# Two transformer layers with biased and linear attention, FP4 and expert FFNs

A Trainium2 kernel in raw Bass, and a series of changes to it. Each change is traced through the code, then its result is given.

The kernel runs a batch of images through two transformer layers as a software pipeline of slots, with 64 slots between the starts of successive images and up to four images in flight. The vector, scalar and tensor engines walk the same `plan.slots()` and call the steps whose table place equals `p`. PSUM is split into two score banks, two turn banks, one bank for `PV`, two gate banks and one for `Y`. `Schedule` numbers each use of the score, turn and gate banks by the images; the engine that reads a bank first waits for the ticket number plus one on `s_ps`, `t_ps` or `g_ps`, and the engine that reads it last raises a taken semaphore. All order between engines, and most of the order between dependent instructions of one engine, comes from semaphore waits written by hand.

## The inputs

The reference program's inputs, by name, type and shape:

~~~text
L0_attn_x: float32 [16, 512, 128]
L0_attn_Wq: float32 [128, 128]
L0_attn_Wk: float32 [128, 128]
L0_attn_Wv: float32 [128, 128]
L0_attn_Wo: float32 [128, 128]
L0_attn_biases: float32 [16, 65]
L0_attn_tau: float32 [16]
L0_ffn_w_gate: float32 [352, 128]
L0_ffn_w_up: float32 [352, 128]
L0_ffn_w_down: float32 [128, 352]
L1_attn_w_qkv: float32 [128, 384]
L1_attn_w_out: float32 [128, 128]
L1_ffn_gate_w: float32 [4, 128]
L1_ffn_eg: float32 [4, 344, 128]
L1_ffn_eu: float32 [4, 344, 128]
L1_ffn_ed: float32 [4, 128, 344]
L1_ffn_sg: float32 [344, 128]
L1_ffn_su: float32 [344, 128]
L1_ffn_sd: float32 [128, 344]
~~~

## The kernel

This version passes the check below. Parts that the changes do not touch are left out, as marked.

~~~python
from contextlib import ExitStack
import numpy as np
import concourse.bass as bass
from concourse import mybir
from concourse.alu_op_type import AluOpType as ALU
ACT = mybir.ActivationFunctionType
AX_X = mybir.AxisListType.X
F32 = mybir.dt.float32
F16 = mybir.dt.float16
I32 = mybir.dt.int32
P = 128
L = 512
T = L // P
D = 128
H = 16
HD = D // H
R = 32
HG = P // R
G = H // HG
WINDOW = 64
MASKED = -1.0e30
NO_MIN = 3.0e38
NV = HD + 1
VW = H * NV + R - NV
I0 = 352
I1 = 344
E = 4
NE = E + 1
# ... lines 29 to 31 left out
BX = T * D // FP4
NT = I0 // FP4
BH = T * I0 // FP4
BW = (6 * D + I0) // FP4
HALF_STEP = 1.5 * 2.0 ** 22
EPS = 1e-5
SC = float(HD) ** -0.25
NQKV1 = 3 * D + E
STEPS = [(g, i) for g in range(G) for i in range(T)]
NS = len(STEPS)
SLOTS = NS * HG
BLOCKS_TO = [sum(i + 1 for _, i in STEPS[:n]) for n in range(NS + 1)]
NBLK = BLOCKS_TO[NS]
RING_AT = [0, 512, 1536, 3072]
NPB = 4
NLIN = 5
ATT = SLOTS
L1 = 2 * SLOTS
TURN_X, FUTURE_X, QKV0, TURN_XQ = 5, 7, 7, 11
GATE0 = (12, 14, 16, 18)
STACK0 = (27, 45, 59, 73)
HID_AMAX, HID_STEP, HID_SCALED = [p + 3 for p in GATE0], 22, (38, 39, 40, 41)
HID_MAGIC, HID_ADD, HID_SUB, HID_MUL = (54, 56, 58, 60), (56, 58, 60, 62), (57, 59, 61, 63), (64, 66, 68, 70)
TURN_H, FUTURE_V, FUTURE_Y = (ATT + 11, ATT + 13, ATT + 13, ATT + 15), ATT + 57, ATT + 59
WO, WO_LAST, ADD_X1 = (L1 + 6, L1 + 8, L1 + 9, L1 + 11), L1 + 12, L1 + 14
TURN_X1, QKV1 = L1 + 19, L1 + 20
KV, TURN_Q32 = (L1 + 29, L1 + 29, L1 + 31), L1 + 29
STACK1 = (L1 + 31, L1 + 35, L1 + 41, L1 + 47)
LIN = [L1 + (33, 35, 39, 41, 43, 45, 49, 51)[v // 2] for v in range(H)]
INTRA = (L1 + 37, L1 + 42, L1 + 46, L1 + 53)
TOT, TURN_O1 = (L1 + 55, L1 + 57, L1 + 59, L1 + 61), L1 + 63
ROUTER = L1 + 30
GATE1 = [L1 + 25 + 5 * u // 2 for u in range(3 * NE)]
DOWN1 = [GATE1[3 * e + 2] + 4 for e in range(NE)]
TURNS = (("x", (TURN_X,)), ("xq", (TURN_XQ,)), ("stack0", STACK0), ("hid", TURN_H), ("xn1", (TURN_X1,)),
         ("stack1", STACK1), ("q32", (TURN_Q32,)), ("intra", INTRA), ("o1", (TURN_O1,)))
EXTRAS = (("fx", (FUTURE_X,)), ("fv", (FUTURE_V,)), ("fy", (FUTURE_Y,)), ("kv", KV), ("lin", LIN), ("tot", TOT))
def at(table, p):
    return [(name, k) for name, places in table for k, place in enumerate(places) if place == p]
class Signal:
    def __init__(self, sem, per):
        self.sem, self.per = sem, per
    def at(self, b, k):
        return b * self.per + k
class Schedule:
    def __init__(self, nb):
        self.nb = nb
        self.turn, self.score, self.g_ps, self.g_taken = {}, {}, {}, {}
        self.units, taken = [], [0, 0]
        def gate_ticket(key, k):
            self.g_ps[key], self.g_taken[key] = len(self.g_ps), taken[k]
            taken[k] += 1
        for f, s in self.slots():
            if self.has(f) and s % 2 == 0:
                self.score["score", f, s] = len(self.score)
                self.score["score", f, s + 1] = len(self.score)
            for blk in self.blocks(f, s):
                self.turn[("probs",) + blk] = len(self.turn)
            for b, p in self.beside(f, s):
                for name, k in at(EXTRAS, p):
                    self.score[name, b, k] = len(self.score)
                for name, k in at(TURNS, p):
                    self.turn[name, b, k] = len(self.turn)
                for layer, p0 in enumerate((QKV0, QKV1)):
                    if 0 <= p - p0 < T:
                        gate_ticket(("qkv", layer, b, p - p0), (p - p0) % 2)
                for layer, places in enumerate((GATE0, GATE1)):
                    if p in places:
                        self.units.append((layer, b, places.index(p)))
                        gate_ticket(("gate", layer, b, places.index(p)), 0)
                    if p - 1 in places:
                        gate_ticket(("up", layer, b, places.index(p - 1)), 1)
        self.unit = {key: n for n, key in enumerate(self.units)}
    def has(self, b):
        return 0 <= b < self.nb
    def slots(self):
        for f in range(-1, self.nb + 2):
            for s in range(SLOTS if f <= self.nb else 8):
                yield f, s
    def beside(self, f, s):
        return [(b, SLOTS * (f - b + 1) + s) for b in range(f - 2, f + 2) if self.has(b)]
    def blocks(self, f, s):
        b, m = divmod(NS * f + s // HG - 2, NS)
        if s % 2 or not self.has(b):
            return []
        return [(b, m, k) for k in (s % HG, s % HG + 1) if k <= STEPS[m][1]]
    def blocks_before(self, f, s):
        return self.blocks(f, s - 3) if s >= 3 else self.blocks(f - 1, SLOTS + s - 3)
def build(nc, x, wq, wk, wv, wo, wo_pad, bias, tau, tau_col_in, wg, wu, wd, wqkv1, wout1, eg, eu, ed,
          cos, sin, ident, tri, inv_row, inv_col, head_mask, head_of, suffix, sel, lower, out):
    NB = x.shape[0]
    plan = Schedule(NB)
    has = plan.has
    with ExitStack() as ctx:
        def sb(name, shape, dt=F32):
            return ctx.enter_context(nc.sbuf_tensor(name, shape, dt))
        def signal(name, per=1):
            return Signal(ctx.enter_context(nc.semaphore(name)), per)
        identf = sb("identf", [P, P])
        ident16 = sb("ident16", [P, P], F16)
        cos_t = sb("cos_t", [P, T, HD])
        sin_t = sb("sin_t", [P, T, HD])
        tri_t = sb("tri_t", [P, P])
# ... lines 135 to 154 left out
        wout1_t = sb("wout1_t", [P, D])
        eg_t = sb("eg_t", [P, NE, I1])
        eu_t = sb("eu_t", [P, NE, I1])
        ed_t = sb("ed_t", [P, NE, 3, D])
        x_t = sb("x_t", [P, T, D])
        x1 = sb("x1", [P, T, D])
# ... lines 161 to 209 left out
        ps = ctx.enter_context(nc.psum_tensor("ps", [P, 8, 512], F32))
        def bank(k):
            return ps[:, k, :]
        def bank16(k):
            return ps[:, k, :].bitcast(F16)
        def score_bank(q):
            return q % 2
        def turn_bank(q):
            return 2 + q % 2
        PV, G0, G1, Y = 4, 5, 6, 7
        WEIGHT_BANKS = (PV, Y, 1)
# ... lines 221 to 303 left out
        def block_index(b, m, k):
            return NBLK * b + BLOCKS_TO[m] + k
# ... lines 306 to 310 left out
        def gate_out_free(eng, layer, b, u):
            if layer == 0:
                if has(b - 1):
                    eng.wait_ge(t_ps.sem, plan.turn["hid", b - 1, u] + 1)
            else:
                e, c = divmod(u, 3)
                if c == 0 and (b or e >= 2):
                    eng.wait_ge(y_ps.sem, y_ps.at(b, e) if e >= 2 else y_ps.at(b - 1, 5 + e))
        def gate_stored(layer, b, u):
            return plan.g_taken["gate", layer, b, u] + 1
        def blocks(ap):
            return ap.rearrange("p (n k) -> p n k", k=FP4)
        block = ctx.enter_context(nc.Block())
        @block.sync
        def _(sp):
            def load(b):
                sp.dma_start(x_t[:, :, :], x[bass.ds(b, 1)].rearrange("b (t p) d -> p (b t) d", p=P)).then_inc(x_in.sem, 16)
            def load_residual(b):
                sp.dma_start(x1[:, :, :], x[bass.ds(b, 1)].rearrange("b (t p) d -> p (b t) d", p=P)).then_inc(x1_in.sem, 16)
            def store(b):
                sp.wait_ge(y_taken.sem, y_taken.at(b, 1 + NE))
                sp.dma_start(out[bass.ds(b, 1)].rearrange("b (t p) d -> p (b t) d", p=P), x1[:, :, :]).then_inc(y_out.sem, 16)
            load(0)
# ... lines 334 to 355 left out
        def _(dve):
            def fp4_steps(src, buf, n, done, b):
                amax, step, rcp = (buf[:, k, 0:n] for k in (0, 1, 0))
                dve.tensor_reduce(amax, blocks(src), AX_X, ALU.max, apply_absolute_value=True).then_inc(done.sem, 1)
                dve.wait_ge(done.sem, done.at(b, 1))
                dve.tensor_scalar(step, amax, 1.0 / 6.0, 1e-12, ALU.mult, ALU.max).then_inc(done.sem, 1)
# ... lines 362 to 379 left out
            W, WM = hid[:, 0:BW * FP4], ring[:, L:L + BW * FP4]
            def weights(s):
# ... lines 382 to 385 left out
                if s == 4:
# ... lines 387 to 389 left out
                    dve.wait_ge(s_wq.sem, 3)
                    dve.tensor_tensor(blocks(W), blocks(W), by_block(q_step[:, 0, 0:BW]), ALU.mult).then_inc(s_wq.sem, 1)
                if s == 6:
                    dve.wait_ge(s_wq.sem, 4)
# ... lines 394 to 396 left out
                if s == 7:
                    dve.wait_ge(s_wq.sem, 7)
                    dve.tensor_tensor(W, W, WM, ALU.subtract).then_inc(s_wq.sem, 1)
                    dve.wait_ge(s_wq.sem, 8)
                    dve.tensor_tensor(blocks(W), blocks(W), by_block(q_step[:, 1, 0:BW]), ALU.mult).then_inc(s_wq.sem, 1)
                if s == 19:
                    dve.wait_ge(s_const.sem, N_CONST)
# ... lines 404 to 420 left out
            def rope(b, layer, t):
                dve.wait_ge(g_ps.sem, plan.g_ps["qkv", layer, b, t] + 1)
                if t >= 2:
                    dve.wait_ge(qk_ok[layer].sem, qk_ok[layer].at(b, t - 1))
                elif layer and has(b + 2):
                    dve.wait_ge(qk_ok[0].sem, qk_ok[0].at(b + 2, t + 3))
                src = bank(G0 + t % 2)[:, 0:2 * D].rearrange("p (h x) -> p h x", x=HD)
# ... lines 428 to 438 left out
            def biased(b, s):
                n, r = divmod(s, HG)
                g, i = STEPS[n]
                w, h = i + 1, HG * g + r
                q = plan.score["score", b, s]
                dve.wait_ge(s_ps.sem, q + 1)
                if r == 0 and NS * b + n >= T:
                    bb, m = divmod(NS * b + n - T, NS)
                    dve.wait_ge(t_ps.sem, plan.turn["probs", bb, m, i] + 1)
                src, dst = bank(score_bank(q))[:, 0:w * P], ring_of(i, r)
                if w <= 2:
                    add = bias_t[:, 1 + h, 256 - w * P:256]
                else:
                    half = w * P // 2
                    src = src.rearrange("p (a n) -> p a n", a=2)
# ... lines 454 to 462 left out
            def store_stack0(b, g):
                q = plan.turn["stack0", b, g]
                dve.wait_ge(t_ps.sem, q + 1)
                dve.tensor_copy(qkT0[:, g, :, :], bank16(turn_bank(q)).rearrange("p (a n) -> p a n", a=2)).then_inc(t_taken[q % 2].sem, 1)
            def from_scores(b, name, k):
                q = plan.score[name, b, k]
                src = bank(score_bank(q))
                dve.wait_ge(s_ps.sem, q + 1)
                if name == "fx":
                    dve.tensor_copy(x_future[:, b % 2, :], src[:, 0:T - 1]).then_inc(s_taken.sem, 1)
                elif name == "fv":
                    dve.tensor_tensor(v_future[:, :, :], src[:, 0:T - 1].unsqueeze(2).broadcast_to([P, T - 1, H]),
                                      head_of_t[:, :].unsqueeze(1).broadcast_to([P, T - 1, H]), ALU.mult).then_inc(s_taken.sem, 1)
                elif name == "fy":
                    dve.tensor_copy(y_future[0:H, :, :], src[0:H, 0:(T - 1) * D].rearrange("p (i d) -> p i d", d=D)).then_inc(s_taken.sem, 1)
                elif name == "kv":
                    mask = head_mask_t[:, :, :].rearrange("p h c -> p (h c)")
                    dve.tensor_tensor(state_d[:, :] if k else state[:, 0, :], src[:, 0:H * NV], mask, ALU.mult).then_inc(s_taken.sem, 1)
                    dve.wait_ge(s_taken.sem, q + 1)
                    if k:
                        dve.tensor_tensor(state[:, k, :], state[:, k - 1, :], state_d[:, :], ALU.add).then_inc(st_ok.sem, 1)
                elif name == "lin":
                    if k >= NLIN:
                        dve.wait_ge(t_ps.sem, plan.turn["intra", b, (k - NLIN) // HG] + 1)
                    dve.tensor_tensor(lin[:, k % NLIN, :, :], src.rearrange("p (t n) -> p t n", n=P),
                                      tri_t[:, :].unsqueeze(1).broadcast_to([P, T, P]), ALU.mult).then_inc(s_taken.sem, 1)
                else:
                    tot = src[:, 0:H * NV].rearrange("p (h c) -> p h c", c=NV)
                    dve.tensor_scalar(den[:, 0, :], tot[:, :, HD], 1e-6, None, ALU.max).then_inc(den_ok.sem, 1)
                    dve.wait_ge(den_ok.sem, den_ok.at(b, k + 1))
                    dve.reciprocal(den[:, 1, :], den[:, 0, :]).then_inc(dr_ok.sem, 1)
                    dve.wait_ge(dr_ok.sem, dr_ok.at(b, k + 1))
# ... lines 495 to 518 left out
            def router(b, k):
                e, s, sel2, wsel = (gs[:, j, :, :] for j in range(4))
                by_expert = lambda v: v.unsqueeze(2).broadcast_to([P, T, E])
                if k == 1:
                    dve.wait_ge(glog_ok.sem, glog_ok.at(b, T))
                elif k == 3:
                    dve.wait_ge(rexp_ok.sem, rexp_ok.at(b, 1))
                else:
                    dve.wait_ge(r_ok.sem, r_ok.at(b, k - 1))
                if k == 1:
                    ins = dve.tensor_reduce(gmax[:, :], gl[:, :, :], AX_X, ALU.max)
                elif k == 2:
                    ins = dve.tensor_tensor(gl[:, :, :], gl[:, :, :], by_expert(gmax[:, :]), ALU.subtract)
                elif k == 3:
                    ins = dve.tensor_reduce(gsum[:, 0, :], e, AX_X, ALU.add)
                elif k == 4:
                    ins = dve.reciprocal(gsum[:, 1, :], gsum[:, 0, :])
                elif k == 5:
                    ins = dve.tensor_tensor(s, e, by_expert(gsum[:, 1, :]), ALU.mult)
                elif k in (6, 7):
                    other = s.unsqueeze(2).broadcast_to([P, T, E, E])
                    own = s.unsqueeze(3).broadcast_to([P, T, E, E])
                    ins = dve.tensor_tensor(gcmp[:, k - 6], other, own, ALU.is_gt if k == 6 else ALU.is_equal)
                elif k == 8:
                    ins = dve.tensor_tensor(gcmp[:, 1], gcmp[:, 1], lower_t[:, :, :].unsqueeze(1).broadcast_to([P, T, E, E]), ALU.mult)
                elif k == 9:
                    ins = dve.tensor_tensor(gcmp[:, 0], gcmp[:, 0], gcmp[:, 1], ALU.add)
                elif k == 10:
                    ins = dve.tensor_reduce(sel2, gcmp[:, 0], AX_X, ALU.add)
                elif k == 11:
                    ins = dve.tensor_scalar(sel2, sel2, 1.5, None, ALU.is_lt)
                elif k == 12:
                    ins = dve.tensor_tensor(wsel, s, sel2, ALU.mult)
                elif k == 13:
                    ins = dve.tensor_reduce(gsum[:, 0, :], wsel, AX_X, ALU.add)
                elif k == 14:
                    ins = dve.tensor_scalar(gsum[:, 0, :], gsum[:, 0, :], 1e-20, None, ALU.add)
                elif k == 15:
                    ins = dve.reciprocal(gsum[:, 1, :], gsum[:, 0, :])
                else:
                    ins = dve.tensor_tensor(comb[:, :, :], wsel, by_expert(gsum[:, 1, :]), ALU.mult)
                ins.then_inc(r_ok.sem, 1)
            def accumulate(b, e):
                dve.wait_ge(y_ps.sem, y_ps.at(b, e + 2))
                y = bank(Y).rearrange("p (t d) -> p t d", t=T)
                if e < E:
                    if e == 0:
                        dve.wait_ge(r_ok.sem, r_ok.at(b, 16))
                    for t in range(T):
                        if e:
                            dve.wait_ge(acc_ok.sem, acc_ok.at(b, (e - 1) * T + t + 1))
                        ins = dve.scalar_tensor_tensor(out=x1[:, t, :], in0=y[:, t, :], scalar=comb[:, t, e:e + 1],
                                                       in1=x1[:, t, :], op0=ALU.mult, op1=ALU.add)
                        ins.then_inc(acc_ok.sem, 1)
                    dve.wait_ge(acc_ok.sem, acc_ok.at(b, (e + 1) * T))
                    dve.nop(nofuse=True).then_inc(y_taken.sem, 1)
                else:
                    dve.tensor_tensor(x1[:, :, :], x1[:, :, :], y, ALU.add).then_inc(y_taken.sem, 1)
# ... lines 577 to 589 left out
            def products(b, p):
                for layer, places in enumerate((GATE0, GATE1)):
                    if p - 1 in places:
                        silu(layer, b, places.index(p - 1))
                    if p - 2 in places:
                        hidden(layer, b, places.index(p - 2))
            def urgent(b, p):
                if p == 2:
                    norm(b, 0, x_t, xn)
                if 0 <= p - QKV0 - 1 < T:
                    rope(b, 0, p - QKV0 - 1)
                if p == ADD_X1:
                    dve.wait_ge(y_ps.sem, y_ps.at(b, 1))
                    dve.wait_ge(x1_in.sem, x1_in.at(b, 16))
                    dve.tensor_tensor(x1[:, :, :], x1[:, :, :], bank(Y).rearrange("p (t d) -> p t d", t=T),
                                      ALU.add).then_inc(y_taken.sem, 1)
                if p == ADD_X1 + 1:
                    dve.wait_ge(y_taken.sem, y_taken.at(b, 1))
                    norm_stats(b, 1, x1)
                if p == ADD_X1 + 3:
                    if has(b + 2):
                        dve.wait_ge(t_ps.sem, plan.turn["xq", b + 2, 0] + 1)
                    norm(b, 1, x1, xn1)
                if 0 <= p - QKV1 - 1 < T:
                    rope(b, 1, p - QKV1 - 1)
                if 0 <= p - QKV1 - 4 < T:
                    elu_high(b, p - QKV1 - 4)
                if 0 <= p - QKV1 - 2 < T:
                    elu_low(b, p - QKV1 - 2)
            def beside(b, p):
                if p == 0:
                    dve.wait_ge(x_in.sem, x_in.at(b, 16))
                    norm_stats(b, 0, x_t)
                if p == 3:
                    dve.wait_ge(xn_ok[0].sem, xn_ok[0].at(b, T))
                    fp4_steps(xn[:, :, :].rearrange("p t d -> p (t d)"), x_step, BX, x_step_ok, b)
                if p == 6:
                    dve.wait_ge(x_scaled.sem, x_scaled.at(b, 1))
                    fp4_magic(x_m[:, :], xq[:, :], x_magic, b)
                if p in HID_AMAX:
                    hidden_amax(b, HID_AMAX.index(p))
                if p == HID_STEP:
                    hidden_step(b)
                if p in HID_MAGIC:
                    hidden_magic(b, HID_MAGIC.index(p))
                if p == ROUTER - 3:
                    router(b, 1)
                    router(b, 2)
                if 0 <= p - ROUTER < 7:
                    router(b, 2 * (p - ROUTER) + 3)
                    router(b, 2 * (p - ROUTER) + 4)
                for e in range(NE):
                    if p == DOWN1[e] + 5:
                        accumulate(b, e)
            for f, s in plan.slots():
                if f == 0 and s == 0:
                    dve.wait_ge(s_late.sem, N_LATE)
                if f == 1 and s == 0:
                    dve.wait_ge(s_l1.sem, N_L1)
                if has(f) and s % 2 == 0:
                    biased(f, s)
                    biased(f, s + 1)
                for b, p in plan.beside(f, s):
                    for name, k in at(EXTRAS, p):
                        from_scores(b, name, k)
                for b, p in plan.beside(f, s):
                    products(b, p)
                for b, p in plan.beside(f, s):
                    urgent(b, p)
                for b, p in plan.beside(f, s):
                    if p in STACK0:
                        store_stack0(b, STACK0.index(p))
                if s % HG == HG - 1 and has(f):
                    row_rcp_of(f, s // HG)
                for b, p in plan.beside(f, s):
                    beside(b, p)
                if f < 0:
                    weights(s)
        @block.gpsimd
        def _(pool):
# ... lines 670 to 674 left out
            def by_block(v, n):
                return v.unsqueeze(2).broadcast_to([P, n, FP4])
            def times_block(dst, src, v, n, done):
                pool.tensor_tensor(blocks(dst), blocks(src), by_block(v, n), ALU.mult).then_inc(done.sem, 1)
            def rstd_of(b, layer):
                pool.wait_ge(mom_ok[layer].sem, mom_ok[layer].at(b, T))
# ... lines 681 to 698 left out
            def part(v, t):
                return v[:, t * I0:(t + 1) * I0]
            def beside(b, p):
                if p == 1:
                    rstd_of(b, 0)
                if p == 4:
                    pool.wait_ge(x_step_ok.sem, x_step_ok.at(b, 3))
                    if has(b - 3):
                        pool.wait_ge(t_ps.sem, plan.turn["o1", b - 3, 0] + 1)
                    times_block(xq[:, :], xn[:, :, :].rearrange("p t d -> p (t d)"), x_step[:, 0, :], BX, x_scaled)
                if p == 7:
# ... lines 710 to 755 left out
        def _(act):
# ... lines 757 to 771 left out
            def stack_high(b, layer, t):
                if layer:
                    act.wait_ge(elu_ok.sem, elu_ok.at(b, t + 1))
                else:
                    act.wait_ge(qk_ok[0].sem, qk_ok[0].at(b, t + 1))
                    if t == 0 and has(b - 1):
                        act.wait_ge(t_ps.sem, plan.turn["stack0", b - 1, G - 1] + 1)
                q = qk[:, t, 0:D].rearrange("p (h x) -> p h x", x=HD).unsqueeze(2).broadcast_to([P, H, 2, HD])
                kk = qk[:, t, D:2 * D].rearrange("p (h x) -> p h x", x=HD).unsqueeze(2).broadcast_to([P, H, 2, HD])
                act.copy(qx[layer][:, t, :, 0:16].rearrange("p h (a x) -> p h a x", x=HD), q).then_inc(hi_ok[layer].sem, 1)
                act.copy(kx[layer][:, t, :, :].rearrange("p h (a x) -> p h a x", x=16)[:, :, :, 0:HD], kk).then_inc(hi_ok[layer].sem, 1)
            def store_stack1(b, g):
                q = plan.turn["stack1", b, g]
                act.wait_ge(t_ps.sem, q + 1)
                act.copy(qkT1[:, g % 2, :, :], bank16(turn_bank(q)).rearrange("p (a n) -> p a n", a=2)).then_inc(t_taken[q % 2].sem, 1)
            def exp_with_sum(b, s):
                n, r = divmod(s, HG)
                act.wait_ge(s_taken.sem, plan.score["score", b, s] + 1)
                if r == 0 and NS * b + n >= 2:
                    act.wait_ge(rcp_ok.sem, NS * b + n - 1)
                e = ring_of(STEPS[n][1], r)
                act.activation(e, e, ACT.Exp, bias=neg_max[:, n % 2, r:r + 1], scale=-1.0,
                               accum_out=row_sum[:, n % 2, r:r + 1]).then_inc(exp_ok.sem, 1)
            def store_probs(b, m, k):
                c, q = block_index(b, m, k), plan.turn["probs", b, m, k]
                act.wait_ge(t_ps.sem, q + 1)
                if c >= NPB:
                    act.wait_ge(pv_ps.sem, c - NPB + 1)
                act.activation(pb[:, c % NPB, :], bank(turn_bank(q)), ACT.Relu).then_inc(t_taken[q % 2].sem, 1)
            def store_o(b, g):
                act.wait_ge(pv_ps.sem, pv_ps.at(b, BLOCKS_TO[T * (g + 1)]))
                if g == 0 and b:
                    act.wait_ge(y_ps.sem, y_ps.at(b - 1, 1))
                act.copy(o_stack[:, g, :], bank(PV)).then_inc(os_ok.sem, 1)
# ... lines 806 to 812 left out
            def elu_exp(b, t):
                act.wait_ge(elum_ok.sem, elum_ok.at(b, t + 1))
                act.activation(elu_m[:, t % 2, :], elu_m[:, t % 2, :], ACT.Exp).then_inc(elue_ok.sem, 1)
            def beside(b, p):
                if p == TURN_X:
                    turned(("x", b, 0), xnT[:, :])
                if p == TURN_XQ:
                    turned(("xq", b, 0), xqT[:, :])
                if 0 <= p - QKV0 - 1 < T:
                    store_v(b, 0, p - QKV0 - 1)
                if 0 <= p - QKV0 - 3 < T:
                    stack_high(b, 0, p - QKV0 - 3)
                for layer, places in enumerate((GATE0, GATE1)):
                    if p in places:
                        tanh_gate(layer, b, places.index(p))
                for name, t in at((("hid", TURN_H),), p):
                    turned(("hid", b, t), hqT[:, t, :, :].rearrange("p c n -> p (c n)"), 3 * P)
                if p == TURN_X1:
                    turned(("xn1", b, 0), xn1T[:, :])
                if 0 <= p - QKV1 - 1 < T:
                    store_v(b, 1, p - QKV1 - 1)
                if 0 <= p - QKV1 - 3 < T:
                    elu_exp(b, p - QKV1 - 3)
                if 0 <= p - QKV1 - 5 < T:
                    stack_high(b, 1, p - QKV1 - 5)
                if p == QKV1 + 8:
                    act.wait_ge(r_ok.sem, r_ok.at(b, 2))
                    act.activation(gs[:, 0, :, :], gl[:, :, :], ACT.Exp).then_inc(rexp_ok.sem, 1)
                if p in STACK1:
                    store_stack1(b, STACK1.index(p))
                if p == TURN_Q32:
                    turned(("q32", b, 0), qT32[:, :])
                if p in INTRA:
                    g = INTRA.index(p)
                    turned(("intra", b, g), nd[:, g, :])
                if p == TURN_O1:
                    turned(("o1", b, 0), oT[:, :])
            act.wait_ge(s_set.sem, 3)
            def store_weights():
                for k in range(3):
                    act.wait_ge(s_wT.sem, k + 1)
                    src = bank(WEIGHT_BANKS[k])
                    if k < 2:
                        act.copy((wgq, wuq)[k][:, :], src[:, 0:384]).then_inc(s_wTs.sem, 1)
                    else:
                        act.copy(wdq[:, 0:2, :], src[:, 0:2 * D].rearrange("p (c d) -> p c d", c=2)).then_inc(s_wTs.sem, 1)
                        act.copy(wdq[0:CH0[2][1], 2, :], src[0:CH0[2][1], 2 * D:3 * D]).then_inc(s_wTs.sem, 1)
            for f, s in plan.slots():
                if f == -1 and s == GATE0[0]:
                    store_weights()
                if f == 1 and s == 0:
                    act.wait_ge(s_setp.sem, 2)
                if has(f) and s % 2 == 0:
                    exp_with_sum(f, s)
                for blk in plan.blocks(f, s):
                    store_probs(*blk)
                if has(f) and s % 2 == 0:
                    exp_with_sum(f, s + 1)
                for b, m, k in plan.blocks_before(f, s):
                    if STEPS[m][1] == T - 1 and k == T - 1:
                        store_o(b, STEPS[m][0])
                for b, p in plan.beside(f, s):
                    beside(b, p)
        @block.tensor
        def _(pe):
# ... lines 878 to 899 left out
            def wait_turned(key):
                q = plan.turn[key]
                pe.wait_ge(t_taken[q % 2].sem, q // 2 + 1)
            def turn(key, src):
                o = bank(turn_bank(turn_ticket(key)))
                for t in range(T):
                    last = pe.transpose(o[:, t * P:(t + 1) * P], src(t), idf)
                last.then_inc(t_ps.sem, 1)
# ... lines 908 to 910 left out
            def qkv(b, layer, t):
                w = wqkv1_t if layer else wqkv0_t
                gate_bank_free(("qkv", layer, b, t), t % 2)
                if t == 0:
                    wait_turned(("xn1" if layer else "x", b, 0))
                pe.matmul(bank(G0 + t % 2)[:, 0:w.shape[1]], (xn1T if layer else xnT)[:, t * P:(t + 1) * P], w[:, :],
                          start=True, stop=True).then_inc(g_ps.sem, 1)
# ... lines 918 to 925 left out
            def scores(b, s):
                n, r = divmod(s, HG)
                g, i = STEPS[n]
                rows = slice(R * r, R * (r + 1))
                if i == 0 and r == 0:
                    wait_turned(("stack0", b, g))
                o = score_ticket(("score", b, s))
                pe.matmul(o[:, 0:(i + 1) * P], qkT0[rows, g, 0, i * P:(i + 1) * P], qkT0[rows, g, 1, 0:(i + 1) * P],
                          start=True, stop=True).then_inc(s_ps.sem, 1)
            def turn_probs(b, m, k):
                i = STEPS[m][1]
                if k == 0:
                    pe.wait_ge(p_ok.sem, p_ok.at(b, HG * (m + 1)))
                o = bank(turn_bank(turn_ticket(("probs", b, m, k))))
                for r in range(HG):
                    last = pe.transpose(o[:, r * P:(r + 1) * P], ring_of(i, r)[:, k * P:(k + 1) * P], idf)
                last.then_inc(t_ps.sem, 1)
            def pv(b, m, k):
                g, i = STEPS[m]
                c = block_index(b, m, k)
                wait_turned(("probs", b, m, k))
                if m == 0 and k == 0:
                    pe.wait_ge(g_taken[1].sem, plan.g_taken["qkv", 0, b, T - 1] + 1)
                if i == 0 and k == 0 and G * b + g:
                    pe.wait_ge(os_ok.sem, os_ok.at(b, g))
                for r in range(HG):
                    v0 = NV * (HG * g + r)
                    last = pe.matmul(bank(PV)[R * r:R * (r + 1), i * P:(i + 1) * P], vx0[:, b % 2, k, v0:v0 + R],
                                     pb[:, c % NPB, r * P:(r + 1) * P], start=(k == 0), stop=(k == i))
                last.then_inc(pv_ps.sem, 1)
            def into_scores(b, name, k):
                if name == "fx":
                    pe.wait_ge(xn_ok[0].sem, xn_ok[0].at(b, T))
                    o = score_ticket((name, b, k))
                    for j in range(1, T):
                        last = pe.matmul(o[:, 0:T - 1], xn[:, j, :], suffix_t[:, j, :], start=(j == 1), stop=(j == T - 1))
                elif name == "fv":
                    o = score_ticket((name, b, k))
                    pe.wait_ge(s_taken.sem, plan.score["fx", b, 0] + 1)
                    last = pe.matmul(o[:, 0:T - 1], wqkv0_t[:, 2 * D:3 * D], x_future[:, b % 2, :], start=True, stop=True)
                elif name == "fy":
                    o = score_ticket((name, b, k))
                    pe.wait_ge(s_taken.sem, plan.score["fv", b, 0] + 1)
                    for i in range(T - 1):
                        last = pe.matmul(o[0:H, i * D:(i + 1) * D], v_future[:, i, :], wo_t[:, :], start=True, stop=True)
                elif name == "kv":
                    pe.wait_ge(elu_ok.sem, elu_ok.at(b, k + 1))
                    pe.wait_ge(g_taken[k % 2].sem, plan.g_taken["qkv", 1, b, k] + 1)
                    o = score_ticket((name, b, k))
                    last = pe.matmul(o[:, 0:H * NV], qk[:, k, D:2 * D], vx1[:, k, 0:H * NV], start=True, stop=True)
                elif name == "lin":
                    g, r = divmod(k, HG)
                    rows = slice(R * r, R * (r + 1))
                    if r == 0:
                        wait_turned(("stack1", b, g))
                    o = score_ticket((name, b, k))
                    for t in range(T):
                        ts = slice(t * P, (t + 1) * P)
                        last = pe.matmul(o[:, ts], qkT1[rows, g % 2, 1, ts], qkT1[rows, g % 2, 0, ts], start=True, stop=True)
                else:
                    if k == 0:
                        for g in range(G):
                            wait_turned(("intra", b, g))
                        wait_turned(("q32", b, 0))
                        pe.wait_ge(st_ok.sem, st_ok.at(b, T - 2))
                    o = score_ticket((name, b, k))
                    ts = slice(k * P, (k + 1) * P)
                    if k:
                        pe.matmul(o[:, 0:H * NV], qT32[:, ts], state[:, k - 1, :], start=True, stop=False)
                    for g in range(G):
                        last = pe.matmul(o[:, g * HG * NV:(g + 1) * HG * NV], nd[:, g, ts], sel_t[:, :], start=(k == 0), stop=(g == G - 1 or k == 0))
                last.then_inc(s_ps.sem, 1)
# ... lines 998 to 1040 left out
            def attention_out_last(b):
# ... lines 1042 to 1045 left out
                last.then_inc(y_ps.sem, 1)
            def intra(b, g):
                pe.wait_ge(s_taken.sem, plan.score["lin", b, HG * g + HG - 1] + 1)
                o = bank(turn_bank(turn_ticket(("intra", b, g))))
                for t in range(T):
                    for r in range(HG):
                        v = HG * g + r
                        last = pe.matmul(o[R * r:R * (r + 1), t * P:(t + 1) * P], vx1[:, t, NV * v:NV * v + R],
                                         lin[:, v % NLIN, t, :], start=True, stop=True)
                last.then_inc(t_ps.sem, 1)
            def down1(b, e, t):
# ... lines 1057 to 1063 left out
                if e == E:
                    pe.matmul(o, oT[:, ts], wout1_t[:, :], start=True, stop=False)
                for c, (r0, n) in enumerate(CH1):
                    last = pe.matmul(o, h1[0:n, e % 2, c, ts], ed_t[0:n, e, c, :], start=(c == 0 and e < E), stop=(c == 2))
                if t == T - 1:
                    last.then_inc(y_ps.sem, 1)
            def beside(b, p):
                if p == TURN_X:
                    pe.wait_ge(xn_ok[0].sem, xn_ok[0].at(b, T))
                    turn(("x", b, 0), lambda t: xn[:, t, :])
                if 0 <= p - QKV0 < T:
                    qkv(b, 0, p - QKV0)
                if p == TURN_XQ:
                    pe.wait_ge(x_fp4.sem, x_fp4.at(b, 3))
                    turn(("xq", b, 0), lambda t: xq[:, t * D:(t + 1) * D])
                for layer, places in enumerate((GATE0, GATE1)):
                    if p in places:
                        gate(layer, b, places.index(p))
                    if p - 1 in places:
                        up(layer, b, places.index(p - 1))
                if p in STACK0:
                    stack(b, 0, STACK0.index(p))
                for name, t in at((("hid", TURN_H),), p):
                    turn_hidden(b, t)
                if p in WO:
                    down0(b, WO.index(p))
                    attention_out(b, WO.index(p))
                if p == WO_LAST:
                    attention_out_last(b)
                if p == TURN_X1:
                    pe.wait_ge(xn_ok[1].sem, xn_ok[1].at(b, T))
                    turn(("xn1", b, 0), lambda t: xn1[:, t, :])
                if 0 <= p - QKV1 < T:
                    qkv(b, 1, p - QKV1)
                if p in STACK1:
                    stack(b, 1, STACK1.index(p))
                if p == TURN_Q32:
                    pe.wait_ge(elu_ok.sem, elu_ok.at(b, T))
                    turn(("q32", b, 0), lambda t: qk[:, t, 0:D])
                if p in INTRA:
                    intra(b, INTRA.index(p))
                if p == TURN_O1:
                    pe.wait_ge(s_taken.sem, plan.score["tot", b, T - 1] + 1)
                    turn(("o1", b, 0), lambda t: o_t[:, t, :])
                for e in range(NE):
                    if 0 <= p - DOWN1[e] < T:
                        down1(b, e, p - DOWN1[e])
            for f, s in plan.slots():
                if f == -1 and s == GATE0[0]:
                    turn_weights()
                    pe.wait_ge(s_wTs.sem, 4)
                if f == 0 and s == 0:
                    pe.wait_ge(s_late.sem, N_LATE)
                    pe.wait_ge(s_set.sem, 5)
                if f == 1 and s == 0:
                    pe.wait_ge(s_l1.sem, N_L1)
                    pe.wait_ge(s_setp.sem, 2)
                if has(f) and s % 2 == 0:
                    scores(f, s)
                    scores(f, s + 1)
                for b, p in plan.beside(f, s):
                    for name, k in at(EXTRAS, p):
                        into_scores(b, name, k)
                for blk in plan.blocks(f, s):
                    turn_probs(*blk)
                for blk in plan.blocks_before(f, s):
                    pv(*blk)
                for b, p in plan.beside(f, s):
                    beside(b, p)
def shape_constants():
    f = np.float32
    pos = np.arange(L, dtype=f)
    inv = (1.0 / f(10000.0) ** (np.arange(HD // 2, dtype=f) / f(HD // 2))).astype(f)
    ang = pos[:, None] * inv[None, :]
    c, s = np.cos(ang, dtype=f), np.sin(ang, dtype=f)
    cos = (np.concatenate([c, c], 1) * f(SC)).reshape(T, P, HD).transpose(1, 0, 2)
    sin = (np.concatenate([-s, s], 1) * f(SC)).reshape(T, P, HD).transpose(1, 0, 2)
    p = np.arange(P)
    head_mask = np.zeros((P, H, 9), f)
    for h in range(H):
        head_mask[HD * h:HD * (h + 1), h, :] = 1
    suffix = np.zeros((P, T, T - 1), f)
    for j in range(T):
        suffix[:, j, 0:j] = 1
    sel = np.zeros((P, HG, NV), f)
    for r in range(HG):
        for c in range(NV):
            sel[R * r + c, r, c] = 1
    head_of = (p[:, None] // HD == np.arange(H)[None, :]).astype(f)
    lower = np.broadcast_to(np.tril(np.ones((E, E), f), -1), (P, E, E))
    return {
        "cos": cos, "sin": sin, "ident": np.eye(P, dtype=f),
        "tri": (p[:, None] <= p[None, :]).astype(f),
        "inv_row": np.broadcast_to(f(1) / (pos + 1), (P, L)), "inv_col": (f(1) / (pos + 1)).reshape(T, P).T,
        "head_mask": head_mask, "head_of": head_of, "suffix": suffix, "sel": sel, "lower": lower,
    }
def kernel(**inputs):
    from concourse import bacc
    from concourse.bass_utils import run_bass_kernel_spmd
    a = {k: np.asarray(v) for k, v in inputs.items()}
    b = a["L0_attn_biases"]
    behind = np.arange(P)[:, None] + WINDOW - np.arange(192)[None, :]
    bias = np.where((behind >= 0) & (behind <= WINDOW), b[:, np.clip(behind, 0, WINDOW)],
                    np.where(behind < 0, np.float32(MASKED), np.float32(0))).astype(np.float32).transpose(1, 0, 2)
    wo = a["L0_attn_Wo"].T
    wo_pad = np.zeros((G, HG, R, D), np.float32)
    wo_pad[:, :, 0:HD, :] = wo.reshape(G, HG, HD, D)
    s = lambda e, w: np.concatenate([a[f"L1_ffn_{e}"], a[f"L1_ffn_{w}"][None]], 0)
    data = {
        "x": a["L0_attn_x"], "wq": a["L0_attn_Wq"].T, "wk": a["L0_attn_Wk"].T, "wv": a["L0_attn_Wv"].T,
        "wo": wo, "wo_pad": wo_pad.transpose(1, 2, 0, 3).reshape(P, G, D), "bias": bias, "tau": a["L0_attn_tau"],
        "tau_col_in": np.concatenate([a["L0_attn_tau"], np.zeros(P - H, np.float32)])[:, None],
        "wg": a["L0_ffn_w_gate"], "wu": a["L0_ffn_w_up"], "wd": a["L0_ffn_w_down"],
        "wqkv1": np.concatenate([a["L1_attn_w_qkv"], a["L1_ffn_gate_w"].T], 1), "wout1": a["L1_attn_w_out"],
        "eg": s("eg", "sg").transpose(2, 0, 1), "eu": s("eu", "su").transpose(2, 0, 1),
        "ed": s("ed", "sd").transpose(0, 2, 1),
    } | shape_constants()
    nc = bacc.Bacc("TRN2", target_bir_lowering=False, num_devices=1)
    arrays, args = {}, {}
    for name, v in data.items():
        v = np.ascontiguousarray(v)
        arrays[name] = v
        args[name] = nc.dram_tensor(name, v.shape, mybir.dt.from_np(v.dtype), kind="ExternalInput").ap()
    out = nc.dram_tensor("out", a["L0_attn_x"].shape, F32, kind="ExternalOutput").ap()
    build(nc, out=out, **args)
    r = run_bass_kernel_spmd(nc, [arrays], core_ids=[0])
    return r.results[0]["out"]
~~~

## The check

Each version is built for the chip and then run in the instruction-level simulator with its race detector on. The run must end, and the outputs must be finite and agree with the reference within bounds. A version can fail by a data race (a PSUM bank conflict among them), a semaphore race, a deadlock, NaN or inf, wrong values, a read of memory that it has not written, or a refusal by the build. The simulator fills memory that was never written with NaN and refuses most reads of bytes that still belong to an earlier tile.

## Change 1, to the kernel above

This one passes the check and is taken as given; some later changes start from it.

~~~diff
--- before.py
+++ after.py
@@ -47,13 +47,13 @@
 NLIN = 5
 ATT = SLOTS
 L1 = 2 * SLOTS
-TURN_X, FUTURE_X, QKV0, TURN_XQ = 5, 7, 7, 11
+TURN_X, FUTURE_X, QKV0, TURN_XQ = 5, 5, 7, 11
 GATE0 = (12, 14, 16, 18)
-STACK0 = (27, 45, 59, 73)
-HID_AMAX, HID_STEP, HID_SCALED = [p + 3 for p in GATE0], 22, (38, 39, 40, 41)
-HID_MAGIC, HID_ADD, HID_SUB, HID_MUL = (54, 56, 58, 60), (56, 58, 60, 62), (57, 59, 61, 63), (64, 66, 68, 70)
-TURN_H, FUTURE_V, FUTURE_Y = (ATT + 11, ATT + 13, ATT + 13, ATT + 15), ATT + 57, ATT + 59
-WO, WO_LAST, ADD_X1 = (L1 + 6, L1 + 8, L1 + 9, L1 + 11), L1 + 12, L1 + 14
+STACK0 = (27, 45, 59, 69)
+HID_AMAX, HID_STEP, HID_SCALED = [p + 3 for p in GATE0], 36, (38, 39, 40, 41)
+HID_MAGIC, HID_ADD, HID_SUB, HID_MUL = (48, 50, 52, 54), (56, 58, 60, 62), (57, 59, 61, 63), (64, 66, 68, 70)
+TURN_H, FUTURE_V, FUTURE_Y = (ATT + 11, ATT + 13, ATT + 13, ATT + 15), ATT + 61, ATT + 63
+WO, WO_LAST, ADD_X1 = (L1 + 7, L1 + 8, L1 + 9, L1 + 11), L1 + 12, L1 + 14
 TURN_X1, QKV1 = L1 + 19, L1 + 20
 KV, TURN_Q32 = (L1 + 29, L1 + 29, L1 + 31), L1 + 29
 STACK1 = (L1 + 31, L1 + 35, L1 + 41, L1 + 47)
~~~

## Change 2, on top of change 1

~~~diff
--- before.py
+++ after.py
@@ -60,9 +60,9 @@
 LIN = [L1 + (33, 35, 39, 41, 43, 45, 49, 51)[v // 2] for v in range(H)]
 INTRA = (L1 + 37, L1 + 42, L1 + 46, L1 + 53)
 TOT, TURN_O1 = (L1 + 55, L1 + 57, L1 + 59, L1 + 61), L1 + 63
-ROUTER = L1 + 30
+ROUTER = L1 + 31
 GATE1 = [L1 + 25 + 5 * u // 2 for u in range(3 * NE)]
-DOWN1 = [GATE1[3 * e + 2] + 4 for e in range(NE)]
+DOWN1 = [GATE1[3 * e + 2] + 4 for e in range(NE - 1)] + [L1 + 65]
 TURNS = (("x", (TURN_X,)), ("xq", (TURN_XQ,)), ("stack0", STACK0), ("hid", TURN_H), ("xn1", (TURN_X1,)),
          ("stack1", STACK1), ("q32", (TURN_Q32,)), ("intra", INTRA), ("o1", (TURN_O1,)))
 EXTRAS = (("fx", (FUTURE_X,)), ("fv", (FUTURE_V,)), ("fy", (FUTURE_Y,)), ("kv", KV), ("lin", LIN), ("tot", TOT))
@@ -85,13 +85,17 @@
             if self.has(f) and s % 2 == 0:
                 self.score["score", f, s] = len(self.score)
                 self.score["score", f, s + 1] = len(self.score)
+            for b, p in self.beside(f, s):
+                if p in INTRA and p % 2 == 0:
+                    self.turn["intra", b, INTRA.index(p)] = len(self.turn)
             for blk in self.blocks(f, s):
                 self.turn[("probs",) + blk] = len(self.turn)
             for b, p in self.beside(f, s):
                 for name, k in at(EXTRAS, p):
                     self.score[name, b, k] = len(self.score)
                 for name, k in at(TURNS, p):
-                    self.turn[name, b, k] = len(self.turn)
+                    if name != "intra" or p % 2:
+                        self.turn[name, b, k] = len(self.turn)
                 for layer, p0 in enumerate((QKV0, QKV1)):
                     if 0 <= p - p0 < T:
                         gate_ticket(("qkv", layer, b, p - p0), (p - p0) % 2)
@@ -116,7 +120,7 @@
             return []
         return [(b, m, k) for k in (s % HG, s % HG + 1) if k <= STEPS[m][1]]
     def blocks_before(self, f, s):
-        return self.blocks(f, s - 3) if s >= 3 else self.blocks(f - 1, SLOTS + s - 3)
+        return self.blocks(*divmod(SLOTS * f + s - 2, SLOTS))
 def build(nc, x, wq, wk, wv, wo, wo_pad, bias, tau, tau_col_in, wg, wu, wd, wqkv1, wout1, eg, eu, ed,
           cos, sin, ident, tri, inv_row, inv_col, head_mask, head_of, suffix, sel, lower, out):
     NB = x.shape[0]
@@ -639,7 +643,7 @@
                     router(b, 2 * (p - ROUTER) + 3)
                     router(b, 2 * (p - ROUTER) + 4)
                 for e in range(NE):
-                    if p == DOWN1[e] + 5:
+                    if p == DOWN1[e] + 4:
                         accumulate(b, e)
             for f, s in plan.slots():
                 if f == 0 and s == 0:
@@ -835,7 +839,7 @@
                     elu_exp(b, p - QKV1 - 3)
                 if 0 <= p - QKV1 - 5 < T:
                     stack_high(b, 1, p - QKV1 - 5)
-                if p == QKV1 + 8:
+                if p == ROUTER - 2:
                     act.wait_ge(r_ok.sem, r_ok.at(b, 2))
                     act.activation(gs[:, 0, :, :], gl[:, :, :], ACT.Exp).then_inc(rexp_ok.sem, 1)
                 if p in STACK1:
@@ -1100,7 +1104,7 @@
                 if p == TURN_Q32:
                     pe.wait_ge(elu_ok.sem, elu_ok.at(b, T))
                     turn(("q32", b, 0), lambda t: qk[:, t, 0:D])
-                if p in INTRA:
+                if p in INTRA and p % 2:
                     intra(b, INTRA.index(p))
                 if p == TURN_O1:
                     pe.wait_ge(s_taken.sem, plan.score["tot", b, T - 1] + 1)
@@ -1121,13 +1125,16 @@
                 if has(f) and s % 2 == 0:
                     scores(f, s)
                     scores(f, s + 1)
+                for blk in plan.blocks_before(f, s):
+                    pv(*blk)
+                for b, p in plan.beside(f, s):
+                    if p in INTRA and p % 2 == 0:
+                        intra(b, INTRA.index(p))
                 for b, p in plan.beside(f, s):
                     for name, k in at(EXTRAS, p):
                         into_scores(b, name, k)
                 for blk in plan.blocks(f, s):
                     turn_probs(*blk)
-                for blk in plan.blocks_before(f, s):
-                    pv(*blk)
                 for b, p in plan.beside(f, s):
                     beside(b, p)
 def shape_constants():
~~~

The change runs pv one slot sooner and ahead of turn_probs, moves even-slot intra calls and tickets forward, and shifts ROUTER, the last DOWN1 and accumulate. Two things are to be checked: whether each intra is issued once, in its plan.turn order, and whether the kv step at k == 2 is ordered after the k == 1 add that reads state_d and writes state.

`INTRA` holds 165, 170, 174 and 181. The early loop takes 170 and 174, and `if p in INTRA and p % 2:` leaves 165 and 181 to `beside`. `Schedule` splits its tickets by the same parity, so each `intra` is issued once and in ticket order.

`KV` holds 157, 157 and 159. At 157 the k = 1 multiply writes `state_d` and raises `s_taken`; the add behind it reads `state_d` and raises `st_ok`. At 159 the k = 2 multiply writes `state_d` after waiting on `s_ps`. In the last image `has(f)` is false, so slot 158 brings no `biased`, and the newest `s_taken` count is the k = 1 multiply's, in front of the add.

In the version it starts from, `router(b, 4)` at 158 waited for `router(b, 3)`, issued behind the add. `ROUTER = L1 + 31` moves both into `beside` of 159, after `from_scores`. The write of `state_d` is unordered against the add's read. Both sit on one queue, yet the race detector wants a semaphore between them.

Verdict: it fails with a data race.

Result: the version failed with a data race.

~~~text
RaceCondition: Single-core race (core 0)
WRITE(state_d) without proper synchronization with prior op READ(state_d) which is DVE instruction #5296, but this WRITE is only synchronized with DVE instructions through #5295.
Prior Instruction I-9732 : DVE TensorTensor wait:S[scores_taken]>=1419 out=[dt.float32@state_set+144:[[432, 128], [1, 144]]] in=[dt.float32@state_set:[[432, 128], [1, 144]], dt.float32@state_d_set:[[144, 128], [1, 144]]] op=AluOpType.add  update:S[state_ready]++1
Current Instruction I-9737 : DVE TensorTensor wait:S[scores_in_psum]>=1420 out=[dt.float32@state_d_set:[[144, 128], [1, 144]]] in=[dt.float32@ps_set+512:[[4096, 128], [1, 144]], dt.float32@head_mask_t_set:[[144, 128], [1, 144]]] op=AluOpType.mult  update:S[scores_taken]++1
~~~

## Change 3, on top of change 1

~~~diff
--- before.py
+++ after.py
@@ -60,9 +60,9 @@
 LIN = [L1 + (33, 35, 39, 41, 43, 45, 49, 51)[v // 2] for v in range(H)]
 INTRA = (L1 + 37, L1 + 42, L1 + 46, L1 + 53)
 TOT, TURN_O1 = (L1 + 55, L1 + 57, L1 + 59, L1 + 61), L1 + 63
-ROUTER = L1 + 30
+ROUTER = L1 + 31
 GATE1 = [L1 + 25 + 5 * u // 2 for u in range(3 * NE)]
-DOWN1 = [GATE1[3 * e + 2] + 4 for e in range(NE)]
+DOWN1 = [GATE1[3 * e + 2] + 4 for e in range(NE - 1)] + [L1 + 65]
 TURNS = (("x", (TURN_X,)), ("xq", (TURN_XQ,)), ("stack0", STACK0), ("hid", TURN_H), ("xn1", (TURN_X1,)),
          ("stack1", STACK1), ("q32", (TURN_Q32,)), ("intra", INTRA), ("o1", (TURN_O1,)))
 EXTRAS = (("fx", (FUTURE_X,)), ("fv", (FUTURE_V,)), ("fy", (FUTURE_Y,)), ("kv", KV), ("lin", LIN), ("tot", TOT))
@@ -85,13 +85,17 @@
             if self.has(f) and s % 2 == 0:
                 self.score["score", f, s] = len(self.score)
                 self.score["score", f, s + 1] = len(self.score)
+            for b, p in self.beside(f, s):
+                if p in INTRA and p % 2 == 0:
+                    self.turn["intra", b, INTRA.index(p)] = len(self.turn)
             for blk in self.blocks(f, s):
                 self.turn[("probs",) + blk] = len(self.turn)
             for b, p in self.beside(f, s):
                 for name, k in at(EXTRAS, p):
                     self.score[name, b, k] = len(self.score)
                 for name, k in at(TURNS, p):
-                    self.turn[name, b, k] = len(self.turn)
+                    if name != "intra" or p % 2:
+                        self.turn[name, b, k] = len(self.turn)
                 for layer, p0 in enumerate((QKV0, QKV1)):
                     if 0 <= p - p0 < T:
                         gate_ticket(("qkv", layer, b, p - p0), (p - p0) % 2)
@@ -116,7 +120,7 @@
             return []
         return [(b, m, k) for k in (s % HG, s % HG + 1) if k <= STEPS[m][1]]
     def blocks_before(self, f, s):
-        return self.blocks(f, s - 3) if s >= 3 else self.blocks(f - 1, SLOTS + s - 3)
+        return self.blocks(*divmod(SLOTS * f + s - 2, SLOTS))
 def build(nc, x, wq, wk, wv, wo, wo_pad, bias, tau, tau_col_in, wg, wu, wd, wqkv1, wout1, eg, eu, ed,
           cos, sin, ident, tri, inv_row, inv_col, head_mask, head_of, suffix, sel, lower, out):
     NB = x.shape[0]
@@ -476,6 +480,8 @@
                 elif name == "fy":
                     dve.tensor_copy(y_future[0:H, :, :], src[0:H, 0:(T - 1) * D].rearrange("p (i d) -> p i d", d=D)).then_inc(s_taken.sem, 1)
                 elif name == "kv":
+                    if k >= 2:
+                        dve.wait_ge(st_ok.sem, st_ok.at(b, k - 1))
                     mask = head_mask_t[:, :, :].rearrange("p h c -> p (h c)")
                     dve.tensor_tensor(state_d[:, :] if k else state[:, 0, :], src[:, 0:H * NV], mask, ALU.mult).then_inc(s_taken.sem, 1)
                     dve.wait_ge(s_taken.sem, q + 1)
@@ -639,7 +645,7 @@
                     router(b, 2 * (p - ROUTER) + 3)
                     router(b, 2 * (p - ROUTER) + 4)
                 for e in range(NE):
-                    if p == DOWN1[e] + 5:
+                    if p == DOWN1[e] + 4:
                         accumulate(b, e)
             for f, s in plan.slots():
                 if f == 0 and s == 0:
@@ -835,7 +841,7 @@
                     elu_exp(b, p - QKV1 - 3)
                 if 0 <= p - QKV1 - 5 < T:
                     stack_high(b, 1, p - QKV1 - 5)
-                if p == QKV1 + 8:
+                if p == ROUTER - 2:
                     act.wait_ge(r_ok.sem, r_ok.at(b, 2))
                     act.activation(gs[:, 0, :, :], gl[:, :, :], ACT.Exp).then_inc(rexp_ok.sem, 1)
                 if p in STACK1:
@@ -1121,13 +1127,16 @@
                 if has(f) and s % 2 == 0:
                     scores(f, s)
                     scores(f, s + 1)
+                for blk in plan.blocks_before(f, s):
+                    pv(*blk)
+                for b, p in plan.beside(f, s):
+                    if p in INTRA and p % 2 == 0:
+                        intra(b, INTRA.index(p))
                 for b, p in plan.beside(f, s):
                     for name, k in at(EXTRAS, p):
                         into_scores(b, name, k)
                 for blk in plan.blocks(f, s):
                     turn_probs(*blk)
-                for blk in plan.blocks_before(f, s):
-                    pv(*blk)
                 for b, p in plan.beside(f, s):
                     beside(b, p)
 def shape_constants():
~~~

The change advances pv and even-slot intra within the tensor loop, retimes ROUTER, the last DOWN1 and accumulate, and adds an st_ok wait to kv. Two things are to be checked: whether the st_ok wait orders the k == 2 write of state_d after the preceding add, and whether every intra key is issued exactly once so that t_ps counts match plan.turn.

`KV` places k = 1 at slot 157 and k = 2 at 159. The k = 1 add reads `state_d` and is the image's first increment of `st_ok`. With k = 2 the new `dve.wait_ge(st_ok.sem, st_ok.at(b, k - 1))` asks for exactly that count before the multiply writes `state_d`, so this order holds.

`Schedule` gives each intra key one ticket. On the tensor engine the new loop calls `intra` at 170 and 174, while `beside` still reads `if p in INTRA:`. Slot 170 therefore runs `intra(b, 1)` twice: 32 matmuls and two increments of `t_ps` for one ticket q.

The first call lifts `t_ps` to q + 1, which releases the copy `turned(("intra", b, g), nd[:, g, :])` over 128 partitions. The second call has the same key, hence the same bank, and its `s_taken` wait for lin 7 is already met. It rewrites all four quadrants beside that read. The Trainium skill's PSUM page calls this a collision that the hardware does not arbitrate. Slot 174 repeats it later.

Verdict: it fails with a data race.

Result: the version failed with a data race.

~~~text
PsumBankConflict: PSUM bank conflict (core 0): Activation READ(ps) and the earlier PE WRITE(ps) both use PSUM bank 2, partitions 0-31, and nothing orders them: the earlier instruction is PE instruction #951 and engine Activation is only synchronized with PE instructions through #938. Two engines may not access one 2048-byte PSUM bank within the same 32-partition quadrant at the same time, reads included and whether or not their bytes overlap (here partitions 0-31 on PE and 0-127 on Activation): the bank is one single-ported RAM per partition and the hardware does not arbitrate. On trn2 the NEFF runs to completion and NRT reports TRAINIUM_NC_ERROR_TYPE_PSUM_COLLISION (NRT_EXEC_COMPLETED_WITH_ERR, code 1004), a colliding read can return corrupted data and a colliding Activation or DVE write is mostly dropped; measured for every pairing of a PE write, an Activation read or write and a DVE read or write in one block, clean across quadrants and across banks. Order the two with a semaphore wait, or put them on different banks. (neuron-cc's scheduler fences such pairs, in a pass concourse does not run; Tile serializes the accesses to each PSUM bank.)
[cut]
~~~

## Change 4, on top of change 1

~~~diff
--- before.py
+++ after.py
@@ -60,9 +60,9 @@
 LIN = [L1 + (33, 35, 39, 41, 43, 45, 49, 51)[v // 2] for v in range(H)]
 INTRA = (L1 + 37, L1 + 42, L1 + 46, L1 + 53)
 TOT, TURN_O1 = (L1 + 55, L1 + 57, L1 + 59, L1 + 61), L1 + 63
-ROUTER = L1 + 30
+ROUTER = L1 + 31
 GATE1 = [L1 + 25 + 5 * u // 2 for u in range(3 * NE)]
-DOWN1 = [GATE1[3 * e + 2] + 4 for e in range(NE)]
+DOWN1 = [GATE1[3 * e + 2] + 4 for e in range(NE - 1)] + [L1 + 65]
 TURNS = (("x", (TURN_X,)), ("xq", (TURN_XQ,)), ("stack0", STACK0), ("hid", TURN_H), ("xn1", (TURN_X1,)),
          ("stack1", STACK1), ("q32", (TURN_Q32,)), ("intra", INTRA), ("o1", (TURN_O1,)))
 EXTRAS = (("fx", (FUTURE_X,)), ("fv", (FUTURE_V,)), ("fy", (FUTURE_Y,)), ("kv", KV), ("lin", LIN), ("tot", TOT))
@@ -85,13 +85,17 @@
             if self.has(f) and s % 2 == 0:
                 self.score["score", f, s] = len(self.score)
                 self.score["score", f, s + 1] = len(self.score)
+            for b, p in self.beside(f, s):
+                if p in INTRA and p % 2 == 0:
+                    self.turn["intra", b, INTRA.index(p)] = len(self.turn)
             for blk in self.blocks(f, s):
                 self.turn[("probs",) + blk] = len(self.turn)
             for b, p in self.beside(f, s):
                 for name, k in at(EXTRAS, p):
                     self.score[name, b, k] = len(self.score)
                 for name, k in at(TURNS, p):
-                    self.turn[name, b, k] = len(self.turn)
+                    if name != "intra" or p % 2:
+                        self.turn[name, b, k] = len(self.turn)
                 for layer, p0 in enumerate((QKV0, QKV1)):
                     if 0 <= p - p0 < T:
                         gate_ticket(("qkv", layer, b, p - p0), (p - p0) % 2)
@@ -116,7 +120,7 @@
             return []
         return [(b, m, k) for k in (s % HG, s % HG + 1) if k <= STEPS[m][1]]
     def blocks_before(self, f, s):
-        return self.blocks(f, s - 3) if s >= 3 else self.blocks(f - 1, SLOTS + s - 3)
+        return self.blocks(*divmod(SLOTS * f + s - 2, SLOTS))
 def build(nc, x, wq, wk, wv, wo, wo_pad, bias, tau, tau_col_in, wg, wu, wd, wqkv1, wout1, eg, eu, ed,
           cos, sin, ident, tri, inv_row, inv_col, head_mask, head_of, suffix, sel, lower, out):
     NB = x.shape[0]
@@ -476,6 +480,8 @@
                 elif name == "fy":
                     dve.tensor_copy(y_future[0:H, :, :], src[0:H, 0:(T - 1) * D].rearrange("p (i d) -> p i d", d=D)).then_inc(s_taken.sem, 1)
                 elif name == "kv":
+                    if k >= 2:
+                        dve.wait_ge(st_ok.sem, st_ok.at(b, k - 1))
                     mask = head_mask_t[:, :, :].rearrange("p h c -> p (h c)")
                     dve.tensor_tensor(state_d[:, :] if k else state[:, 0, :], src[:, 0:H * NV], mask, ALU.mult).then_inc(s_taken.sem, 1)
                     dve.wait_ge(s_taken.sem, q + 1)
@@ -639,7 +645,7 @@
                     router(b, 2 * (p - ROUTER) + 3)
                     router(b, 2 * (p - ROUTER) + 4)
                 for e in range(NE):
-                    if p == DOWN1[e] + 5:
+                    if p == DOWN1[e] + 4:
                         accumulate(b, e)
             for f, s in plan.slots():
                 if f == 0 and s == 0:
@@ -835,7 +841,7 @@
                     elu_exp(b, p - QKV1 - 3)
                 if 0 <= p - QKV1 - 5 < T:
                     stack_high(b, 1, p - QKV1 - 5)
-                if p == QKV1 + 8:
+                if p == ROUTER - 2:
                     act.wait_ge(r_ok.sem, r_ok.at(b, 2))
                     act.activation(gs[:, 0, :, :], gl[:, :, :], ACT.Exp).then_inc(rexp_ok.sem, 1)
                 if p in STACK1:
@@ -1100,7 +1106,7 @@
                 if p == TURN_Q32:
                     pe.wait_ge(elu_ok.sem, elu_ok.at(b, T))
                     turn(("q32", b, 0), lambda t: qk[:, t, 0:D])
-                if p in INTRA:
+                if p in INTRA and p % 2:
                     intra(b, INTRA.index(p))
                 if p == TURN_O1:
                     pe.wait_ge(s_taken.sem, plan.score["tot", b, T - 1] + 1)
@@ -1121,13 +1127,16 @@
                 if has(f) and s % 2 == 0:
                     scores(f, s)
                     scores(f, s + 1)
+                for blk in plan.blocks_before(f, s):
+                    pv(*blk)
+                for b, p in plan.beside(f, s):
+                    if p in INTRA and p % 2 == 0:
+                        intra(b, INTRA.index(p))
                 for b, p in plan.beside(f, s):
                     for name, k in at(EXTRAS, p):
                         into_scores(b, name, k)
                 for blk in plan.blocks(f, s):
                     turn_probs(*blk)
-                for blk in plan.blocks_before(f, s):
-                    pv(*blk)
                 for b, p in plan.beside(f, s):
                     beside(b, p)
 def shape_constants():
~~~

The change moves pv and even-slot intra ahead of the extras and turn_probs, limits the later intra call to odd places, retimes ROUTER, DOWN1 and accumulate, and adds an st_ok wait. Two things are to be checked: whether the ACT engine can drain turn_bank in the ticket order the tensor engine now uses, and whether state_d and state are ordered between successive kv steps.

Places 170 and 174 are s = 42 and 46. There `blocks` looks at step 8 with i = 0 and step 9 with i = 1, and k in (2, 3) exceeds both, so no probs ticket shares a slot with an early `intra`. ACT's order, probs and then `beside`, matches the tickets. The early loop issues 170 and 174, `beside` issues 165 and 181: one `t_ps` increment per ticket. The lin steps they need are at 169 and 173 or before. `store_probs` at slot x waits for block c - 4, turned by x - 4, whose `pv` is issued by x - 2.

The k = 1 add reads `state_d`, writes `state[:, 1, :]` and raises `st_ok` to `at(b, 1)`. At k = 2 the multiply waits for that count, which covers the overwrite of `state_d` and the later read of `state[:, 1, :]`. Behind the k = 2 add, `router(b, 4)` waits for `router(b, 3)`, ordering the next image's kv.

Router step 16 is at 165; `accumulate(b, 0)`, at 166, waits for `r_ok.at(b, 16)`.

Verdict: it passes the check.

Result: the version passed the check.

## Change 5, to the kernel above

~~~diff
--- before.py
+++ after.py
@@ -1121,13 +1121,16 @@
                 if has(f) and s % 2 == 0:
                     scores(f, s)
                     scores(f, s + 1)
+                for blk in plan.blocks_before(f, s):
+                    pv(*blk)
+                for b, p in plan.beside(f, s):
+                    if p in INTRA and p % 2 == 0:
+                        intra(b, INTRA.index(p))
                 for b, p in plan.beside(f, s):
                     for name, k in at(EXTRAS, p):
                         into_scores(b, name, k)
                 for blk in plan.blocks(f, s):
                     turn_probs(*blk)
-                for blk in plan.blocks_before(f, s):
-                    pv(*blk)
                 for b, p in plan.beside(f, s):
                     beside(b, p)
 def shape_constants():
@@ -1178,7 +1181,7 @@
         "eg": s("eg", "sg").transpose(2, 0, 1), "eu": s("eu", "su").transpose(2, 0, 1),
         "ed": s("ed", "sd").transpose(0, 2, 1),
     } | shape_constants()
-    nc = bacc.Bacc("TRN2", target_bir_lowering=False, num_devices=1)
+    nc = bacc.Bacc("TRN2", target_bir_lowering=False, num_devices=1, dynamic_dma_scratch_size=8192)
     arrays, args = {}, {}
     for name, v in data.items():
         v = np.ascontiguousarray(v)
~~~

The change moves pv ahead of turn_probs in the tensor loop, adds an intra call there for even INTRA places, and passes dynamic_dma_scratch_size=8192 to Bacc. Two things are to be checked: whether pv finds each pb slot filled and its wait on t_taken can be met from the new position, and whether t_ps rises exactly once for each ticket in plan.turn.

`blocks` returns an empty list for odd s, and `blocks_before` looks three slots back, so `turn_probs` runs in even slots and `pv` in odd ones. Swapping the two loops leaves their mutual order as it was. ACT stores a block in the slot x where it is turned; with c >= `NPB` that store waits for the `pv` of block c - 4, turned by x - 4 and issued by x - 1. The `t_taken` wait in `pv` can be met, and the `pb` slot is filled.

`plan.turn` holds one ticket q for `("intra", b, 1)`, place 170. The new loop calls `intra` there because 170 is even; `beside`, untouched, reads `if p in INTRA:` and calls it again in the same slot. `t_ps` rises twice for q.

The first rise, to q + 1, releases ACT's copy of that bank into `nd[:, 1, :]`. The second call uses the same key and bank, its wait on lin 7 already met, and its 16 matmuls write all four 32-partition strips with nothing between them and the copy. Two engines meet in one PSUM bank and quadrant. Place 174 doubles likewise, later.

Verdict: it fails with a data race.

Result: the version failed with a data race.

~~~text
PsumBankConflict: PSUM bank conflict (core 0): Activation READ(ps) and the earlier PE WRITE(ps) both use PSUM bank 2, partitions 0-31, and nothing orders them: the earlier instruction is PE instruction #947 and engine Activation is only synchronized with PE instructions through #934. Two engines may not access one 2048-byte PSUM bank within the same 32-partition quadrant at the same time, reads included and whether or not their bytes overlap (here partitions 0-31 on PE and 0-127 on Activation): the bank is one single-ported RAM per partition and the hardware does not arbitrate. On trn2 the NEFF runs to completion and NRT reports TRAINIUM_NC_ERROR_TYPE_PSUM_COLLISION (NRT_EXEC_COMPLETED_WITH_ERR, code 1004), a colliding read can return corrupted data and a colliding Activation or DVE write is mostly dropped; measured for every pairing of a PE write, an Activation read or write and a DVE read or write in one block, clean across quadrants and across banks. Order the two with a semaphore wait, or put them on different banks. (neuron-cc's scheduler fences such pairs, in a pass concourse does not run; Tile serializes the accesses to each PSUM bank.)
[cut]
~~~
